# Moving two more incidence adds per hyper block from the accumulating DMA to the vector engine, with a smaller step ring

A Trainium2 kernel in raw Bass, reviewed for correctness before it was run.

## The reference

~~~python
import numpy as np
import jax
import jax.numpy as jnp
def _softmax(x, axis=-1):
    return jax.nn.softmax(x, axis=axis)
def _gelu(x):
    return jax.nn.gelu(x, approximate=True)
def _silu(x):
    return jax.nn.silu(x)
def _sigmoid(x):
    return jax.nn.sigmoid(x)
def _layernorm(x, axis=-1, eps=1e-05):
    m = jnp.mean(x, axis=axis, keepdims=True)
    v = jnp.var(x, axis=axis, keepdims=True)
    return (x - m) / jnp.sqrt(v + eps)
def _scatter_add(tgt, idx, src, axis=0):
    return tgt.at[idx].add(src)
def _segment_sum(src, seg, n):
    return jax.ops.segment_sum(src, seg, n)
kernel_name = 'mk_adj_preln_d2_adj_r2_7ed9c2'
def setup_inputs(seed: int=0):
    np.random.seed(seed)
    _w = jnp.asarray
    def _rec_inputs():
        import jax
        import jax.numpy as jnp
        _gk = jax.random.key(seed)
        x = 7.22e-05 + 1 * jax.random.normal(jax.random.fold_in(_gk, 1), (4096, 256), jnp.float32)
        _a = jax.random.bernoulli(jax.random.fold_in(_gk, 2), 0.000488281, (4096, 4096))
        _a = jnp.logical_or(_a, jnp.eye(4096, dtype=bool))
        _af = _a.astype(jnp.float32)
        _af = _af * jax.random.uniform(jax.random.fold_in(_gk, 3), (4096, 4096), jnp.float32, 0.05, 1)
        adj = _af
        return (x, adj)
    x, adj = _rec_inputs()
    def _L0_gnn_setup():
        import jax, jax.numpy as jnp
        import numpy as np
        N, NFEAT, NHID = (8192, 256, 256)
        def _gc_layer(x, adj, W):
            support = adj @ x
            h = jnp.concatenate([x, support], axis=1)
            return h @ W
        key = jax.random.key(seed)
        k1, k2, k3, k4 = jax.random.split(key, 4)
        x = jax.random.normal(k1, (N, NFEAT), dtype=jnp.float32)
        adj = jax.random.uniform(k2, (N, N), dtype=jnp.float32)
        stdv1 = 1.0 / np.sqrt(NHID)
        W1 = jax.random.uniform(k3, (2 * NFEAT, NHID), dtype=jnp.float32, minval=-stdv1, maxval=stdv1)
        W2 = jax.random.uniform(k4, (2 * NHID, NHID), dtype=jnp.float32, minval=-stdv1, maxval=stdv1)
        return {'x': x, 'adj': adj, 'W1': W1, 'W2': W2}
    _L0_gnn_all = _L0_gnn_setup()
    _L0_gnn_in = {k: v for k, v in _L0_gnn_all.items() if k in ('W1', 'W2')}
    del _L0_gnn_all
    def _L1_gnn_setup():
        import jax, jax.numpy as jnp
        import numpy as np
        N = 4096
        D = 256
        EPS = 1e-12
        key = jax.random.key(seed)
        k1, k2 = jax.random.split(key)
        cur = jax.random.normal(k1, (N, D), dtype=jnp.float32)
        incidence_m = jax.random.normal(k2, (N, N), dtype=jnp.float32)
        return {'cur': cur, 'incidence_m': incidence_m}
    _L1_gnn_all = _L1_gnn_setup()
    _L1_gnn_in = {k: v for k, v in _L1_gnn_all.items() if k in ()}
    del _L1_gnn_all
    return {'x': x, 'adj': adj, 'L0_gnn_W1': _L0_gnn_in['W1'], 'L0_gnn_W2': _L0_gnn_in['W2']}
def reference(x, adj, L0_gnn_W1, L0_gnn_W2):
    import jax
    import jax.numpy as jnp
    def _L0_gnn_ref(x, adj, W1, W2):
        import jax, jax.numpy as jnp
        import numpy as np
        N, NFEAT, NHID = (8192, 256, 256)
        def _gc_layer(x, adj, W):
            support = adj @ x
            h = jnp.concatenate([x, support], axis=1)
            return h @ W
        h = jax.nn.relu(_gc_layer(x, adj, W1))
        h = jax.nn.relu(_gc_layer(h, adj, W2))
        return h
    def _L1_gnn_ref(cur, incidence_m):
        import jax, jax.numpy as jnp
        import numpy as np
        N = 4096
        D = 256
        EPS = 1e-12
        mask = incidence_m > 0
        head = jax.lax.stop_gradient(mask.astype(incidence_m.dtype))
        head = head / jnp.maximum(jnp.sqrt(jnp.sum(head * head, axis=-1, keepdims=True)), EPS)
        inc = incidence_m + head
        edge_fea = inc @ cur
        edge_degree = jnp.sum(inc, axis=-1, keepdims=True)
        return edge_fea / edge_degree
    h = jnp.maximum(_layernorm(x, axis=-1), 0.0)
    x = x + _L0_gnn_ref(h, adj, L0_gnn_W1, L0_gnn_W2)
    h = jnp.maximum(_layernorm(x, axis=-1), 0.0)
    x = x + _L1_gnn_ref(h, adj)
    return x
_drawn_inputs = setup_inputs
def setup_inputs(seed=0):
    import zlib
    import numpy as np
    out = dict(_drawn_inputs(seed))
    spreads = {}
    factors = {}
    for name, (base, spread) in spreads.items():
        noise = np.random.default_rng([zlib.crc32(name.encode()), seed]).standard_normal(out[name].shape)
        drawn = base * np.exp(spread * noise) if base else spread * noise
        out[name] = jnp.asarray(drawn.astype(out[name].dtype))
    for name, factor in factors.items():
        out[name] = (out[name] * factor).astype(out[name].dtype)
    return out
~~~

## The kernel before

This version passed the check below.

Parts that the change does not touch are left out, as marked.

~~~python
import concourse.bass as bass
from concourse import mybir
from contextlib import ExitStack
P = 128
N = 4096
D = 256
K = D // P
BW = 512
NB = N // BW
IT = BW // P
CT = 2
CW = CT * BW
NC = N // (P * CT)
RING, RING_MORE = 4, 4
HI_RING = 4
LO_RING, LO_MORE = 2, 2
LN_EPS = 1e-5
NORM_EPS = 1e-12
GRAPH_1, GRAPH_2, HYPER = range(3)
WA_1, WB, WA_2 = range(3)
HI, LO = range(2)
WHOLE = range(1, NC, 4)
WHOLE_FIRST = range(3 * NC // 8, NC - NC // NB)
ADDED = range(1, NC, 2)
ADD_RING = 4
LO_LAG = 3
TAKE = 1
MAKE = 3
SPLIT_MADE, SPLIT_MADE_HI = 5, 7
STATS, ROOT, RSTD = 5, 7, 7
NORM, SPLIT_NORM = 9, 9
TAKE_HYPER = 2
STATS_HYPER, ROOT_HYPER, RSTD_HYPER, NORM_HYPER, SPLIT_NORM_HYPER = 7, 7, 9, 9, 12
WA_AT = (4, 9)
FOLD = 2
COUNT, COUNT_TAKE = 10, 14
SPREAD, FETCH, STORE_OUT = 1, 3, 11
FINISH = 9
LN_STEPS = 6
LN_HEAD = NB // 2
HEAD_RING = 4
HEAD_CHUNKS = NC // NB
def gnn_kernel(nc, adj_t, x_rows, x_cols, w, out, h_mem, g_mem, x1_mem, rn_mem, rd_mem):
    f32, f32r = mybir.dt.float32, mybir.dt.float32r
    ALU, ACT = mybir.AluOpType, mybir.ActivationFunctionType
    with ExitStack() as ctx:
        def sb(name, shape, dt=f32, where=ctx):
            return where.enter_context(nc.sbuf_tensor(name, shape, dt))
        def sem(name):
            return ctx.enter_context(nc.semaphore(name))
        with ExitStack() as graph_only:
            g_lo_1 = sb("g_lo1", [P, N // P, D], f32r, graph_only)
        with ExitStack() as head_only:
            h_head = sb("h_head", [P, 2, HEAD_RING, CW], f32r, head_only)
        raw_more = sb("raw_more", [P, RING_MORE, CW])
        lo_more = sb("lo_more", [P, LO_MORE, CW], f32r)
        step_more = sb("step_more", [P, CW])
        rd_row = sb("rd_row", [P, CW])
        g_lo = [sb("g_lo0", [P, N // P, D], f32r), g_lo_1]
        with ExitStack() as head_only:
            x_all = sb("x_all", [P, NB, IT, D], f32, head_only)
        with ExitStack() as graph_only:
            g_hi_1 = sb("g_hi1", [P, N // P, D], f32r, graph_only)
        g_whole = sb("g_whole", [P, N // P, D])
        g_hi = [sb("g_hi0", [P, N // P, D], f32r), g_hi_1]
        raw = sb("raw", [P, RING, CW])
        hi = sb("hi", [P, HI_RING, CW], f32r)
        lo = sb("lo", [P, LO_RING, CW], f32r)
        with ExitStack() as graph_only:
            w_hi = sb("w_hi", [P, 3, K, D], f32r, graph_only)
            w_lo = sb("w_lo", [P, 3, K, D], f32r, graph_only)
            h_old = sb("h_old", [P, 2, BW], f32r, graph_only)
        step_added = sb("step_added", [P, ADD_RING, CW])
        xblk = sb("xblk", [P, K, BW])
        nat = sb("nat", [P, IT, D])
        acc = sb("acc", [P, CW])
        ident = sb("ident", [P, P])
        ones = sb("ones", [P, 2])
        ones_r = sb("ones_r", [P, 2], f32r)
        stats = sb("stats", [P, 2 * IT, 6])
        mv = sb("mv", [P, 2 * IT, 2])
        nmean2 = sb("nmean2", [P, 2 * IT])
        var = sb("var", [P, 2 * IT])
        root = sb("root", [P, 2 * IT])
        quot = sb("quot", [P, 2 * IT])
        rstd = sb("rstd", [P, 2 * IT])
        shift = sb("shift", [P, 2 * IT])
        cnt = sb("cnt", [P, N // P])
        rsum = sb("rsum", [P, N // P])
        col_a = sb("col_a", [P, N // P])
        col_b = sb("col_b", [P, N // P])
        rn = sb("rn", [P, N // P])
        rdeg = sb("rdeg", [P, N // P])
        with ExitStack() as early:
            h_new = sb("h_new", [P, 2, K, BW], f32r, early)
            count_fold = sb("count_fold", [P, BW], f32r, early)
        rn_row = sb("rn_row", [P, 2, BW])
        acc_late = sb("acc_late", [P, CW])
        row = sb("row", [N // P, 4 * P])
        acc_end = [nat[:, :, :].rearrange("p t d -> p (t d)"), acc_late[:, :]]
        folded = [count_fold[:, :], acc_late[:, 0:BW]]
        main = ctx.enter_context(nc.psum_tensor("main", [P, 2, K, BW], f32))
        turned = ctx.enter_context(nc.psum_tensor("turned", [P, K, BW], f32))
        made = ctx.enter_context(nc.psum_tensor("made", [P, IT, D], f32))
        made_of = [made[:, :, :], main[:, 1, :, :].rearrange("p k (t d) -> p (k t) d", d=D)]
        raw_full = [sem(f"raw_full{r}") for r in range(RING + RING_MORE)]
        inc_ready = sem("inc_ready")
        inc_added = [sem(f"inc_added{r}") for r in range(ADD_RING)]
        hi_ready = sem("hi_ready")
        lo_ready = sem("lo_ready")
        acc_step = sem("acc_step")
        fold_ready = sem("fold_ready")
        chunk_done = sem("chunk_done")
        h_hi_ready = sem("h_hi_ready")
        h_lo_ready = sem("h_lo_ready")
        h_stored = sem("h_stored")
        h_loaded = sem("h_loaded")
        h_used = sem("h_used")
        turned_done = sem("turned_done")
        head_stored = [sem(f"head_stored{s}") for s in range(HEAD_RING)]
        w_read = sem("w_read")
        made_done = sem("made_done")
        g_hi_ready = sem("g_hi_ready")
        g_lo_ready = sem("g_lo_ready")
        x_loaded = [sem(f"x_loaded{i}") for i in range(LN_HEAD)]
        normed = sem("normed")
        g_stored = sem("g_stored")
        g_loaded = [sem(f"g_loaded{b}") for b in range(NB)]
        xblk_loaded = sem("xblk_loaded")
        xblk_ready = sem("xblk_ready")
        xblk_stored = sem("xblk_stored")
        out_stored = sem("out_stored")
        ln_step = sem("ln_step")
        quot_ready = sem("quot_ready")
        var_ready = sem("var_ready")
        root_ready = sem("root_ready")
        rstd_ready = sem("rstd_ready")
        w_loaded = [sem(f"w_loaded{n}") for n in range(4)]
        w_hi_ready = sem("w_hi_ready")
        w_lo_ready = sem("w_lo_ready")
        cols_done = sem("cols_done")
        cols_taken = sem("cols_taken")
        cols_step = sem("cols_step")
        norm_root = sem("norm_root")
        row_turned = sem("row_turned")
        row_ready = sem("row_ready")
        row_stored = sem("row_stored")
        rn_loaded = [sem(f"rn_loaded{s}") for s in range(2)]
        rd_loaded = sem("rd_loaded")
        product = sem("product")
        const_step = sem("const_step")
        ones_ready = sem("ones_ready")
        stats_seen = sem("stats_seen")
        block_seen = sem("block_seen")
        block = ctx.enter_context(nc.Block())
        def blocks(eng, one):
            for layer in (GRAPH_1, GRAPH_2, HYPER):
                for b in range(2):
                    if layer or b:
                        one(NB * layer + b, layer, b, b)
                with eng.Fori(1, NB // 2) as pair:
                    for half in range(2):
                        b = 2 * pair + half
                        one(b + NB * layer, layer, b, half)
        def head_chunks(b):
            return range(b * HEAD_CHUNKS, (b + 1) * HEAD_CHUNKS) if b >= 0 else range(0)
        def head_part(part, b):
            return h_head[:, part, b % HEAD_RING, :]
        def is_first(q):
            return isinstance(q, int) and q == 0
        def is_at(q, number):
            return isinstance(q, int) and q == number
        def before(q, layer, b):
            if isinstance(b, int) and b == 0:
                return layer - 1, NB - 1
            return layer, b - 1
        def tiles(b):
            return bass.ds(b * IT, IT)
        W_ORDER = [(1, WB), (0, WA_1), (2, WA_2), (3, WB)]
        w_raw = [xblk[:, n, :].rearrange("p (k d) -> p k d", k=K) for n in range(2)]
        w_raw += [nat[:, 2 * n:2 * n + 2, :] for n in range(2)]
        def whole(q, layer, c):
            return layer == HYPER and c in (WHOLE_FIRST if is_at(q, 2 * NB) else WHOLE)
        def split_list(q, layer):
            return [c for c in range(NC) if not whole(q, layer, c)]
        def splits(q, layer, c):
            here = sum(not whole(q, layer, a) for a in range(c))
            if layer != HYPER or is_at(q, 2 * NB):
                return q * NC + here
# ... lines 190 to 196 left out
        def ring_of(layer):
            return RING + RING_MORE if layer == HYPER else RING
        def raw_at(layer, c):
            r = c % ring_of(layer)
            return raw[:, r, :] if r < RING else raw_more[:, r - RING, :]
        def wait_raw(eng, q, layer, c):
            ring = ring_of(layer)
            loads = 16 * (c // ring + 1)
            if layer != HYPER:
                eng.wait_ge(raw_full[c % ring], q * (16 * NC // ring) + loads)
            else:
                if c % ring < RING:
                    loads += 2 * NB * (16 * NC // RING)
                eng.wait_ge(raw_full[c % ring], (q - 2 * NB) * (16 * NC // ring) + loads)
        def lo_ring(layer):
            return LO_RING + LO_MORE if layer == HYPER else LO_RING
        def lo_at(q, layer, c):
            r = slot(q, layer, c, lo_ring(layer))
            return lo[:, r, :] if r < LO_RING else lo_more[:, r - LO_RING, :]
        def lo_free(q, layer, c):
            n = split_list(q, layer).index(c)
# ... lines 218 to 221 left out
            return last_of_slot(q, layer, c, lo_ring(layer))
        def by_dma(q, c):
            return not is_at(q, 2 * NB) and c in ADDED
        def sums(q, c):
            here = sum(not by_dma(q, a) for a in range(c))
            if is_at(q, 2 * NB):
                return here
            return (q - (2 * NB + 1)) * (NC - len(ADDED)) + NC + here
        def added(q, c):
            return (q - (2 * NB + 1)) * (16 * len(ADDED) // ADD_RING) + 16 * (ADDED.index(c) // ADD_RING + 1)
        def add_slot(c):
            return ADDED.index(c) % ADD_RING
        def wait_inc(eng, q, c):
            if by_dma(q, c):
                eng.wait_ge(inc_added[add_slot(c)], added(q, c))
            else:
                eng.wait_ge(inc_ready, sums(q, c + 1))
        def last_of_slot(q, layer, c, ring):
# ... lines 240 to 247 left out
        def _(sp):
# ... lines 249 to 255 left out
            def load(q, layer, b, c):
                if is_first(q) and c < RING:
                    return
                new = is_at(q, 2 * NB) and RING <= c < RING + RING_MORE
                back = RING if is_at(q, 2 * NB) and c < RING else ring_of(layer)
                old_q, old_layer, old_c = chunk_before(q, layer, c, back)
                if new:
                    sp.wait_ge(chunk_done, q * NC)
                elif whole(old_q, old_layer, old_c):
                    sp.wait_ge(chunk_done, old_q * NC + (old_c + 1))
                else:
                    sp.wait_ge(hi_ready, splits(old_q, old_layer, old_c + 1))
                    sp.wait_ge(lo_ready, splits(old_q, old_layer, old_c + 1))
# ... lines 269 to 285 left out
        def _(pool):
# ... lines 287 to 293 left out
            def load_h(q, layer, b, k):
                if not (is_first(q) and k == 0):
                    pool.wait_ge(h_used, q * K + k)
                pool.dma_start(h_old[:, :, :].bitcast(f32), h_mem[layer, b, k, :, :, :]).then_inc(h_loaded, 16)
# ... lines 298 to 305 left out
            def load_x_cols(b):
                if not is_at(b, 0):
                    pool.wait_ge(made_done, b + 2 * NB)
                load_xblk(x_cols[b, :, :])
# ... lines 310 to 385 left out
            def last(b, half):
                q = b + 2 * NB
                for c in ADDED:
                    add_chunk(q, c)
                    if c == SPREAD and not is_at(b, NB - 1):
                        pool.wait_ge(acc_step, q * NC)
                        spread(rn_row[:, 1 - half, :], rn_mem, b + 1, rn_loaded[1 - half])
                    if c == FETCH:
                        if is_at(b, 1):
                            store_row(2, rd_mem)
                            pool.wait_ge(made_done, 3 * NB)
                        fetch(b - 1)
                    if c == STORE_OUT:
                        store_out(b - 1)
            last(1, 1)
# ... lines 401 to 408 left out
        def _(act):
# ... lines 410 to 436 left out
            def after_graph_1(c, q, b, half):
                if c == TAKE:
                    act.wait_ge(chunk_done, q * NC)
                    if not is_at(q, 1):
                        act.wait_ge(h_stored, (q - 1) * 16)
                        act.wait_ge(made_done, q + (NB - 1))
# ... lines 443 to 446 left out
            def after_graph_2(c, q, b, half):
                late = is_at(q, 2 * NB)
                if c == (ROOT_HYPER if late else ROOT):
                    ln_root(q - NB + LN_HEAD, IT)
                if c == (NORM_HYPER if late else NORM):
                    act.wait_ge(rstd_ready, q - NB + LN_HEAD)
                    if is_at(q, NB + 1):
                        act.wait_ge(cols_done, NB)
                    else:
                        act.wait_ge(g_lo_ready, q + (NB - 1))
                        act.wait_ge(g_stored, (q - (NB + 1)) * 16)
# ... lines 458 to 462 left out
                    g_hi_from(nat[:, :, :], g_hi[0], b)
            def after_counts(c, q, dest, b):
                if c == COUNT_TAKE:
                    act.wait_ge(cols_done, q)
                    nc.scalar.activation(dest[:, tiles(b)], turned[:, 0, 0:2 * IT:2], ACT.Copy).then_inc(cols_taken, 1)
            def take_row(number):
                act.wait_ge(row_turned, number)
                if number > 1:
                    act.wait_ge(row_stored, 16 * (number - 1))
                nc.scalar.activation(row[:, 0:P], turned[0:N // P, 0, 0:P], ACT.Copy).then_inc(row_ready, 1)
            def split_chunk(q, layer, c):
                if layer == HYPER:
                    wait_inc(act, q, c)
                else:
                    wait_raw(act, q, layer, c)
                if not (is_first(q) and c < HI_RING):
                    act.wait_ge(chunk_done, last_of_slot(q, layer, c, HI_RING))
                nc.scalar.activation(hi[:, slot(q, layer, c, HI_RING), :], raw_at(layer, c), ACT.Copy
                                     ).then_inc(hi_ready, 1)
            act.wait_ge(const_step, 2)
            nc.scalar.activation(ones_r[:, :], ones[:, :], ACT.Copy).then_inc(ones_ready, 1)
            split_w(0)
            ln_root(1, 2 * IT)
            head_norm(0)
            for b in range(NB):
                head_h(b)
                if b + 1 < NB:
                    head_norm(b + 1)
                for c in head_chunks(b - 1):
                    split_chunk(0, GRAPH_1, c)
                if b % 2 == 0 and b + 2 < NB:
                    ln_root(b // 2 + 2, 2 * IT)
                if b < 2:
                    split_w(b + 1)
                head_g(b)
            split_w(3)
            for c in head_chunks(NB - 1):
                split_chunk(0, GRAPH_1, c)
            def one(q, layer, b, half):
                for c in range(NC):
                    if not whole(q, layer, c):
                        split_chunk(q, layer, c)
                    if not is_first(q):
                        was, last_b = before(q, layer, b)
                        if was == GRAPH_1:
                            after_graph_1(c, q, last_b, 1 - half)
                            after_counts(c, q, cnt, last_b)
                        if was == GRAPH_2:
                            after_graph_2(c, q, last_b, 1 - half)
                            after_counts(c, q, rsum, last_b)
                    if is_at(q, NB) and c == NC - 1:
                        act.wait_ge(cols_step, 1)
                        nc.scalar.activation(col_b[:, :], col_a[:, :], ACT.Sqrt).then_inc(norm_root, 1)
                    if is_at(q, NB + 1) and c == 5:
                        take_row(1)
                    if is_at(q, 2 * NB + 1) and c == 3:
                        take_row(2)
            blocks(act, one)
        @block.vector
        def _(dve):
            def lo_of(dest, value, high, relu=False):
                if relu:
                    return nc.vector.scalar_tensor_tensor(out=dest, in0=value, scalar=0.0, in1=high.bitcast(f32),
                                                          op0=ALU.max, op1=ALU.subtract)
                return nc.vector.tensor_tensor(dest, value, high.bitcast(f32), ALU.subtract)
            def split_w(n):
                dve.wait_ge(w_hi_ready, n + 1)
                lo_of(w_lo[:, W_ORDER[n][1], :, :], w_raw[n], w_hi[:, W_ORDER[n][1], :, :]).then_inc(w_lo_ready, 1)
            def ln_sums(sources, at=0):
                for t, source in enumerate(sources):
                    ins = nc.vector.bn_stats(stats[:, at + t, :], source)
                return ins
            def ln_stats(sums, n, width):
                step = (n - 1) * LN_STEPS
                sums.then_inc(ln_step, 1)
                dve.wait_ge(ln_step, step + 1)
                dve.sem_inc(stats_seen, 1)
                for t in range(width):
                    ins = nc.vector.bn_aggr(mv[:, t, :], stats[:, t, :])
                ins.then_inc(ln_step, 1)
                dve.wait_ge(ln_step, step + 2)
                nc.vector.tensor_scalar(var[:, 0:width], mv[:, 0:width, 1], LN_EPS, None, ALU.add
                                        ).then_inc(var_ready, 1)
                nc.vector.tensor_scalar(nmean2[:, 0:width], mv[:, 0:width, 0], -2.0, None, ALU.mult
                                        ).then_inc(ln_step, 1)
            def ln_rstd(n, width):
                step = (n - 1) * LN_STEPS
                part = slice(0, width)
                dve.wait_ge(root_ready, n)
                nc.vector.reciprocal(quot[:, part], root[:, part]).then_inc(ln_step, 1)
                dve.wait_ge(ln_step, step + 4)
                nc.vector.tensor_tensor(quot[:, part], quot[:, part], var[:, part], ALU.mult).then_inc(ln_step, 1)
                dve.wait_ge(ln_step, step + 5)
                nc.vector.tensor_tensor(quot[:, part], quot[:, part], root[:, part], ALU.add).then_inc(ln_step, 1)
                dve.wait_ge(ln_step, step + 6)
                nc.vector.reciprocal(quot[:, part], quot[:, part]).then_inc(quot_ready, 1)
                dve.wait_ge(quot_ready, n)
                nc.vector.tensor_scalar(rstd[:, part], quot[:, part], 2.0, None, ALU.mult)
                nc.vector.tensor_tensor(shift[:, part], quot[:, part], nmean2[:, part], ALU.mult
                                        ).then_inc(rstd_ready, 1)
            def head_sums(b):
                return ln_sums([x_all[:, b, t, :] for t in range(IT)], b % 2 * IT)
            def head_h(b):
                dve.wait_ge(h_hi_ready, b + 1)
                lo_of(head_part(LO, b).rearrange("p (k n) -> p k n", k=K), turned[:, :, :],
                      head_part(HI, b).rearrange("p (k n) -> p k n", k=K)).then_inc(h_lo_ready, 1)
            def head_g(b):
                dve.wait_ge(g_hi_ready, b + 1)
                lo_of(g_lo[0][:, tiles(b), :], made_of[b % 2], g_hi[0][:, tiles(b), :]).then_inc(g_lo_ready, 1)
            def sum_chunk(q, layer, c):
                chunk = raw_at(layer, c)
                if not (is_first(q) and c == 0):
                    dve.wait_ge(acc_step, q * NC + c)
                dest = acc[:, :]
                if c == NC - 1:
                    dest = acc_end[layer]
                    if not is_first(q):
                        dve.wait_ge(cols_done, q)
                    if is_at(q, NB):
                        dve.wait_ge(h_stored, 16 * NB)
                if layer == GRAPH_1 and c == 0:
                    ins = nc.vector.tensor_scalar(dest, chunk, 0.0, None, ALU.is_gt)
                elif layer == GRAPH_1:
                    ins = nc.vector.scalar_tensor_tensor(out=dest, in0=chunk, scalar=0.0, in1=acc[:, :],
                                                         op0=ALU.is_gt, op1=ALU.add)
                elif c == 0:
                    ins = nc.vector.tensor_copy(dest, chunk)
                else:
                    ins = nc.vector.tensor_tensor(dest, acc[:, :], chunk, ALU.add)
                ins.then_inc(acc_step, 1)
            def fold(q, was):
                dve.wait_ge(acc_step, q * NC)
                nc.vector.tensor_tensor(folded[was], acc_end[was][:, 0:BW], acc_end[was][:, BW:CW],
                                        ALU.add).then_inc(fold_ready, 1)
            def split_chunk(q, layer, c):
                if not (is_first(q) and c < LO_RING):
                    dve.wait_ge(chunk_done, lo_free(q, layer, c))
                dve.wait_ge(hi_ready, splits(q, layer, c + 1))
                lo_of(lo_at(q, layer, c), raw_at(layer, c),
                      hi[:, slot(q, layer, c, HI_RING), :]).then_inc(lo_ready, 1)
            def step_at(q, c):
                if by_dma(q, c):
                    return step_added[:, add_slot(c), :]
                if is_at(q, 2 * NB):
                    return acc[:, :] if c % 2 == 0 or c < RING else step_more[:, :]
                return acc[:, :] if c % 4 == 0 else step_more[:, :]
            def incidence(q, c, half):
                scale = rn_row[:, half, :].rearrange("p (a n) -> p a n", a=1).broadcast_to([P, CT, BW])
                if is_at(q, 2 * NB) and c == 0:
                    dve.wait_ge(acc_step, q * NC)
                elif is_at(q, 2 * NB) and c == RING + 1:
                    dve.wait_ge(chunk_done, q * NC)
                elif is_at(q, 2 * NB) and c <= RING:
                    dve.wait_ge(inc_ready, sums(q, c))
                elif not by_dma(q, c):
                    dve.wait_ge(inc_ready, sums(q, c) - 1)
                elif is_at(q, 2 * NB + 1) and ADDED.index(c) < ADD_RING:
                    dve.wait_ge(h_used, 2 * NB * K)
                else:
                    dve.wait_ge(inc_added[add_slot(c)], added(q, c) - 16)
                nc.vector.scalar_tensor_tensor(
                    out=step_at(q, c).rearrange("p (t n) -> p t n", t=CT),
                    in0=raw_at(HYPER, c).rearrange("p (t n) -> p t n", t=CT), scalar=0.0, in1=scale,
                    op0=ALU.is_gt, op1=ALU.mult).then_inc(acc_step, 1)
            def add_incidence(q, c):
                dve.wait_ge(acc_step, q * NC + (c + 1))
                nc.vector.tensor_tensor(raw_at(HYPER, c), raw_at(HYPER, c), step_at(q, c),
                                        ALU.add).then_inc(inc_ready, 1)
            def behind(q, layer, c):
                early = is_at(q, 2 * NB)
                old_q, _, old_c = chunk_before(q, layer, c, 1)
                if not (early and c <= RING) and not by_dma(old_q, old_c):
                    add_incidence(old_q, old_c)
                lag = LO_LAG
                if early:
                    lag = 1 if c <= RING else 2
                old_q, old_layer, old_c = chunk_before(q, layer, c, lag)
                if early and c == RING + 1:
                    return
                if old_layer == HYPER and not whole(old_q, old_layer, old_c):
                    split_chunk(old_q, old_layer, old_c)
            def after_graph_1(c, q, b, half):
                if c == TAKE:
                    dve.wait_ge(h_hi_ready, q + NB)
                    lo_of(h_new[:, LO, :, :], main[:, half, :, :], h_new[:, HI, :, :],
                          relu=True).then_inc(h_lo_ready, 1)
                if c == SPLIT_MADE:
                    if is_at(q, 1):
                        for ring in head_stored:
                            dve.wait_ge(ring, 32 * NB // HEAD_RING)
                    dve.wait_ge(g_hi_ready, q + NB)
                    lo_of(g_lo[1][:, tiles(b), :], made[:, :, :], g_hi[1][:, tiles(b), :]).then_inc(g_lo_ready, 1)
            def after_graph_2(c, q, b, half):
                if c == (TAKE_HYPER if is_at(q, 2 * NB) else TAKE):
                    dve.wait_ge(chunk_done, q * NC)
                    dve.wait_ge(xblk_loaded, (q - NB) * 16)
                    nc.vector.scalar_tensor_tensor(out=xblk[:, :, :], in0=main[:, half, :, :], scalar=0.0,
                                                   in1=xblk[:, :, :], op0=ALU.max, op1=ALU.add
                                                   ).then_inc(xblk_ready, 1)
                late = is_at(q, 2 * NB)
                if c == (STATS_HYPER if late else STATS):
                    dve.wait_ge(made_done, q + NB)
                    ln_stats(ln_sums([made[:, t, :] for t in range(IT)]), q - NB + LN_HEAD, IT)
                if c == (RSTD_HYPER if late else RSTD):
                    ln_rstd(q - NB + LN_HEAD, IT)
                if c == (SPLIT_NORM_HYPER if late else SPLIT_NORM):
                    dve.wait_ge(g_hi_ready, q + NB)
                    lo_of(g_lo[0][:, tiles(b), :], nat[:, :, :], g_hi[0][:, tiles(b), :]).then_inc(g_lo_ready, 1)
            def after_hyper(q, half):
                dve.wait_ge(chunk_done, q * NC)
                dve.wait_ge(rd_loaded, (q - 2 * NB) * 16)
                scale = rd_row[:, 0:BW].rearrange("p (a n) -> p a n", a=1).broadcast_to([P, K, BW])
                result = nat[:, :, :].rearrange("p t d -> p (t d)").rearrange("p (k n) -> p k n", k=K)
                nc.vector.tensor_tensor(result, main[:, half, :, :], scale, ALU.mult).then_inc(product, 1)
                dve.wait_ge(product, q - 2 * NB)
                dve.wait_ge(xblk_loaded, (q - NB) * 16)
                nc.vector.tensor_tensor(xblk[:, :, :], result, xblk[:, :, :], ALU.add).then_inc(xblk_ready, 1)
            def norms():
                dve.wait_ge(norm_root, 1)
                nc.vector.reciprocal(rn[:, :], col_b[:, :]).then_inc(cols_step, 1)
                dve.wait_ge(cols_step, 2)
                nc.vector.tensor_tensor(rn[:, :], rn[:, :], col_a[:, :], ALU.mult).then_inc(cols_step, 1)
                dve.wait_ge(cols_step, 3)
                nc.vector.tensor_tensor(rn[:, :], rn[:, :], col_b[:, :], ALU.add).then_inc(cols_step, 1)
                dve.wait_ge(cols_step, 4)
                nc.vector.tensor_scalar(rn[:, :], rn[:, :], 0.5, NORM_EPS, ALU.mult, ALU.max).then_inc(cols_step, 1)
                dve.wait_ge(cols_step, 5)
                nc.vector.reciprocal(rn[:, :], rn[:, :]).then_inc(cols_step, 1)
            def degrees():
                dve.wait_ge(cols_taken, 2 * NB)
                nc.vector.tensor_tensor(col_a[:, :], cnt[:, :], rn[:, :], ALU.mult).then_inc(cols_step, 1)
                dve.wait_ge(cols_step, 7)
                nc.vector.tensor_tensor(col_a[:, :], col_a[:, :], rsum[:, :], ALU.add).then_inc(cols_step, 1)
                dve.wait_ge(cols_step, 8)
                nc.vector.reciprocal(rdeg[:, :], col_a[:, :]).then_inc(cols_step, 1)
            def head_chunk(c):
                wait_raw(dve, 0, GRAPH_1, c)
                sum_chunk(0, GRAPH_1, c)
                split_chunk(0, GRAPH_1, c)
            dve.wait_ge(x_loaded[0], 16)
            head_sums(0)
            ln_stats(head_sums(1), 1, 2 * IT)
            ln_rstd(1, 2 * IT)
            split_w(0)
            for b in range(NB):
                chunks = head_chunks(b - 1)
                stats_now = b % 2 == 0 and b + 2 < NB
                head_h(b)
                for c in chunks[:1]:
                    head_chunk(c)
                if stats_now:
                    dve.wait_ge(x_loaded[b // 2 + 1], 16)
                    dve.wait_ge(normed, b + 2)
                    head_sums(b + 2)
                    ln_stats(head_sums(b + 3), b // 2 + 2, 2 * IT)
                for c in chunks[1:]:
                    head_chunk(c)
                if stats_now:
                    ln_rstd(b // 2 + 2, 2 * IT)
                if b < 2:
                    split_w(b + 1)
                head_g(b)
            split_w(3)
            for c in head_chunks(NB - 1):
                head_chunk(c)
            def one(q, layer, b, half):
                for c in range(NC):
                    wait_raw(dve, q, layer, c)
                    if layer == HYPER:
                        if c == 0:
                            loads = 1 if isinstance(b, int) else None
                            if loads:
                                dve.wait_ge(rn_loaded[half], 16)
                            else:
                                dve.wait_ge(rn_loaded[half], (b - half) * 8 + 16)
                        if is_at(q, 2 * NB) and 0 < c <= RING:
                            add_incidence(q, c - 1)
                        incidence(q, c, half)
                        behind(q, layer, c)
                    else:
                        sum_chunk(q, layer, c)
                        split_chunk(q, layer, c)
                    if not is_first(q):
                        was, last_b = before(q, layer, b)
                        if was == GRAPH_1:
                            after_graph_1(c, q, last_b, 1 - half)
                        if was == GRAPH_2:
                            after_graph_2(c, q, last_b, 1 - half)
                        if was != HYPER and c == FOLD:
                            fold(q, was)
                        if was == HYPER and c == FINISH:
# ... lines 754 to 763 left out
            for c in range(NC - LO_LAG, NC):
                if not whole(3 * NB - 1, HYPER, c):
                    split_chunk(3 * NB - 1, HYPER, c)
            after_hyper(3 * NB, 1)
        @block.tensor
        def _(pe):
# ... lines 770 to 804 left out
            def sum_columns(q, was):
                pe.wait_ge(fold_ready, q)
                if not is_at(q, 1):
                    pe.wait_ge(cols_taken, q - 1)
                if is_at(q, NB + 1):
# ... lines 810 to 834 left out
            def products(q, layer, b, half, c):
                ends = c == NC - 1
                if whole(q, layer, c):
# ... lines 838 to 840 left out
                    for s in range(CT):
                        for f in range(K):
                            ins = nc.tensor.matmul(main[:, half, f, :],
                                                   g_whole[:, c * CT + s, f * P:(f + 1) * P],
                                                   raw_at(layer, c)[:, s * BW:(s + 1) * BW],
                                                   start=c + s == 0, stop=ends and s == CT - 1)
                else:
                    pe.wait_ge(hi_ready, splits(q, layer, c + 1))
                    pe.wait_ge(lo_ready, splits(q, layer, c + 1))
# ... lines 850 to 874 left out
            def one(q, layer, b, half):
                if not is_at(q, 1):
                    if layer == GRAPH_1 or is_at(q, NB) or is_at(q, NB + 1):
                        pe.wait_ge(h_lo_ready, q + (NB - 1))
                    else:
                        pe.wait_ge(xblk_ready, q - (NB + 1))
                if isinstance(b, int) and b == 0:
# ... lines 882 to 898 left out
def kernel(x, adj, L0_gnn_W1, L0_gnn_W2):
# ... lines 900 to 912 left out
    ins = [nc.dram_tensor(name, a.shape, f32, kind="ExternalInput").ap() for name, a in arrays.items()]
    out = nc.dram_tensor("out", (NB, P, K * BW), f32, kind="ExternalOutput").ap()
    h_mem = nc.dram_tensor("h_mem", (2, NB, K, P, 2, BW), f32, kind="Internal").ap()
    g_mem = nc.dram_tensor("g_mem", (NB, P, IT, D), f32, kind="Internal").ap()
    x1_mem = nc.dram_tensor("x1_mem", (NB, P, K * BW), f32, kind="Internal").ap()
    rn_mem = nc.dram_tensor("rn_mem", (NB, BW), f32, kind="Internal").ap()
    rd_mem = nc.dram_tensor("rd_mem", (NB, BW), f32, kind="Internal").ap()
# ... lines 920 to 923 left out
~~~

## The change

In the hypergraph layer, half of the chunks of each block after the first had their incidence term added by an accumulating DMA. This version takes chunks 1 and 9 off that path, so that six of the sixteen chunks use the DMA and the vector engine adds the other ten. The ring of step buffers for the DMA shrinks from four to three, so that six adds still divide evenly over it. The vector engine's two step buffers alternate by the count of its own chunks, and the spread of the next norm row moves to the first chunk that the DMA still handles.

~~~diff
--- before.py
+++ after.py
@@ -20,10 +20,10 @@
 WA_1, WB, WA_2 = range(3)
 HI, LO = range(2)
 WHOLE = range(1, NC, 4)
 WHOLE_FIRST = range(3 * NC // 8, NC - NC // NB)
-ADDED = range(1, NC, 2)
-ADD_RING = 4
+ADDED = [c for c in range(1, NC, 2) if c % (NC // 2) != 1]
+ADD_RING = 3
 LO_LAG = 3
 TAKE = 1
 MAKE = 3
 SPLIT_MADE, SPLIT_MADE_HI = 5, 7
@@ -33,9 +33,9 @@
 STATS_HYPER, ROOT_HYPER, RSTD_HYPER, NORM_HYPER, SPLIT_NORM_HYPER = 7, 7, 9, 9, 12
 WA_AT = (4, 9)
 FOLD = 2
 COUNT, COUNT_TAKE = 10, 14
-SPREAD, FETCH, STORE_OUT = 1, 3, 11
+SPREAD, FETCH, STORE_OUT = 3, 3, 11
 FINISH = 9
 LN_STEPS = 6
 LN_HEAD = NB // 2
 HEAD_RING = 4
@@ -604,9 +604,9 @@
                 if by_dma(q, c):
                     return step_added[:, add_slot(c), :]
                 if is_at(q, 2 * NB):
                     return acc[:, :] if c % 2 == 0 or c < RING else step_more[:, :]
-                return acc[:, :] if c % 4 == 0 else step_more[:, :]
+                return acc[:, :] if sum(not by_dma(q, a) for a in range(c)) % 2 == 0 else step_more[:, :]
             def incidence(q, c, half):
                 scale = rn_row[:, half, :].rearrange("p (a n) -> p a n", a=1).broadcast_to([P, CT, BW])
                 if is_at(q, 2 * NB) and c == 0:
                     dve.wait_ge(acc_step, q * NC)
~~~

## The check

The check is the build for the chip, then a run in the instruction-level simulator with its race detector on. The run must end, and the outputs must be finite and agree with the reference within bounds. The ways it can end:

A. it passes
B. a data race: two accesses to the same memory (SBUF, PSUM or DRAM) that nothing orders, a PSUM bank conflict among them
C. a semaphore race: a wait that different increments can meet, or an increment or clear that is not ordered with a wait and can change what the wait sees
D. deadlock or hang: instructions wait on each other for ever, whether the build finds the cycle, the simulator stops, or the run times out
E. NaN or inf turns up in an output or on the way
F. wrong values: finite, but they differ from the reference by more than the check allows
G. a read of memory that was never written or still holds another tile's data, or an access out of bounds
H. the build refuses the kernel: no space, an operand or instruction that the hardware rules do not allow, or a check of the builder such as low-precision accumulation
I. the chip stops the program with an error

## The review, before the run

**Values after the change.** `NC` is 16. `ADDED` is [3, 5, 7, 11, 13, 15]. The vector engine's own chunks after the first hyper block are 0, 1, 2, 4, 6, 8, 9, 10, 12, 14, which is ten.

**Semaphore counts, safe.**
- `added` gives 16*6//3 = 32 per block for each ring semaphore, which is two adds per slot.
- `sums` gives 10 per block after the 16 of the first.
- In `incidence`, the wait `inc_ready >= sums(q, c) - 1` needs all adds but the last. When c-1 is also a vector chunk (c = 1, 2, 9, 10), `behind` has issued exactly that many. There is no self-deadlock.

**`acc` / `step_more`, safe.** The parity rule gives 0 acc, 1 more, 2 acc, 4 more, through 14 more. Ten is even, so the next block starts on `acc`. At q=17, c=0 waits for 15 adds, which covers chunk 14 of q=16 on `acc`. Chunk 1 waits for 16, which covers chunk 15 on `step_more`.

**Pool schedule, safe.** `SPREAD`, `FETCH` and `STORE_OUT` (3, 3, 11) are all in `ADDED`. The spread still waits on `acc_step >= q * NC`, so the old `rn_row` half has been read. The row is needed only in the next block.

**First use of `step_added`, safe.** It waits on `h_used >= 2*NB*K`. Its three slots now cover only `w_hi` and `w_lo`.

**SBUF layout, the place to distrust.** The kernel overlays tensors by closing an `ExitStack` and allocating again over the freed bytes. It must overlay: without sharing, the tensors would exceed the roughly 208 KiB per partition that the Trainium skill's SBUF page calls usable. With sharing they come to about 212,688 bytes.

The overlays were sized to match exactly:
- `g_lo_1` and `h_head` are each 32768 bytes. They match `raw_more` + `lo_more` + `step_more` + `rd_row` (16384 + 8192 + 4096 + 4096).
- `w_hi` + `w_lo` + `h_old` are 6144 + 6144 + 4096 = 16384. They matched `step_added` at 4 * 4096 = 16384.

`sb("step_added", [P, ADD_RING, CW])` now takes only 12288 bytes. From the base at 172032, it ends at 184320. The next allocation, `xblk = sb("xblk", [P, K, BW])`, is 4096 bytes and lands at 184320..188416. Those are exactly the bytes of `h_old`.

**Are the lifetimes of `h_old` and `xblk` disjoint?** They are not.
- `h_old` is loaded by `load_h` twice per block through all of GRAPH_1 and GRAPH_2. The only reuse guard shown is `pool.wait_ge(h_used, q * K + k)`. The tensor engine reads it near chunks 4 and 9 (`WA_AT`).
- `xblk` holds the residual columns in GRAPH_2. `load_x_cols` waits only on `made_done` (for b = 0 it does not wait on that). The vector engine rewrites it at `TAKE` with `in1=xblk[:, :, :]`. It then feeds the transposes at `MAKE` and the x1 store.

For block q of GRAPH_2, `load_h(q, 0)` may go once chunk 9 of q-1 is done. Nothing shown makes it wait for `xblk_ready`, `made_done` or `xblk_stored`. It can therefore land on `xblk` before or during the update at chunk 1 and the transposes at chunk 3.

In the other direction, `load_x_cols(b)` waits for the transposes at chunk 3 of q = NB + b. The reads of `h_old` at chunks 4 and 9 of that block are still to come. Sharing the Pool queue does not order the two DMA writes: the Trainium skill's DMA page says that only a completion semaphore does. Some hidden Pool lines could add waits, but nothing shown keeps the two contents apart.

The race detector should report this in the second graph layer, before any output is compared. On a chip the result could be wrong values.

**Other regions.** Tensors after `xblk` move down by 4096 bytes together. The `early` overlay still matches its replacement (8192 + 2048 against 4096 + 4096 + 2048). Space shrinks, so the build should not refuse it. Shapes, dtypes and arithmetic of the adds are unchanged.

Chances: A 5%, B 84%, C 1%, D 2%, E 1%, F 4%, G 2%, H 1%, I 0%.

Forecast: B

## The result

The version failed with a data race.

~~~text
RaceCondition: Single-core race (core 0)
WRITE(h_old) without proper synchronization with prior op READ(xblk) which is DVE instruction #51, but this WRITE is only synchronized with DVE instructions through #26. The current op is SDMA packets on SWDGE queue 0 (qPoolDynamic) engines 0,1,2,3,4,5,6,7,8,9,10,11,12,13,14,15 (#4 on engine 0).
Prior Instruction I-2863 : DVE TensorTensor wait:S[w_hi_ready]>=2 out=[dt.float32r@w_lo_set:[[1536, 128], [1, 512]]] in=[dt.float32@xblk_set+512:[[1024, 128], [1, 512]], dt.float32@w_hi_set:[[1536, 128], [1, 512]]] op=AluOpType.subtract  update:S[w_lo_ready]++1
Current Instruction I-1298 :  PL DMACopy wait:S[head_stored0]>=32 out=[dt.float32@h_old_set:[[1024, 128], [1, 1024]]] in=[dt.float32@h_mem_set:[[1024, 128], [1, 1024]]] queue=qPoolDynamic mode=Copy oob_is_err=True cce_op=AluOpType.bypass single_packet=False ant_dge_precooked=False  update:S[h_loaded]+=16
~~~

## The repair

A later version passed the same check. Against the failing version:

~~~diff
--- before.py
+++ after.py
@@ -63,20 +63,20 @@
             g_hi_1 = sb("g_hi1", [P, N // P, D], f32r, graph_only)
         g_whole = sb("g_whole", [P, N // P, D])
         g_hi = [sb("g_hi0", [P, N // P, D], f32r), g_hi_1]
         raw = sb("raw", [P, RING, CW])
         hi = sb("hi", [P, HI_RING, CW], f32r)
         lo = sb("lo", [P, LO_RING, CW], f32r)
         with ExitStack() as graph_only:
             w_hi = sb("w_hi", [P, 3, K, D], f32r, graph_only)
             w_lo = sb("w_lo", [P, 3, K, D], f32r, graph_only)
-            h_old = sb("h_old", [P, 2, BW], f32r, graph_only)
         step_added = sb("step_added", [P, ADD_RING, CW])
+        h_old = sb("h_old", [P, 2, BW], f32r)
         xblk = sb("xblk", [P, K, BW])
         nat = sb("nat", [P, IT, D])
         acc = sb("acc", [P, CW])
         ident = sb("ident", [P, P])
         ones = sb("ones", [P, 2])
         ones_r = sb("ones_r", [P, 2], f32r)
         stats = sb("stats", [P, 2 * IT, 6])
         mv = sb("mv", [P, 2 * IT, 2])
         nmean2 = sb("nmean2", [P, 2 * IT])
~~~

## Why

**The cause is an address, not a semaphore.** The kernel reuses SBUF by closing an `ExitStack` and allocating over the freed bytes. Before the change, `w_hi`, `w_lo` and `h_old` took 6144 + 6144 + 4096 = 16384 bytes per partition. `step_added` with four slots covered exactly those 16384 bytes, so `xblk` began after them.

`ADD_RING = 3` makes `step_added` 12288 bytes. It now covers only `w_hi` and `w_lo`. The next allocation, `xblk = sb("xblk", [P, K, BW])`, is 4096 bytes and falls on all of `h_old`. The message shows this directly: a write to `h_old` conflicts with a read of `xblk`, two differently named tensors.

**The reader.** `xblk` is also the staging place for two raw weights: `w_raw = [xblk[:, n, :].rearrange("p (k d) -> p k d", k=K) for n in range(2)]`. The prior instruction waits on `w_hi_ready` >= 2 and reads `xblk_set+512`. That is `split_w(1)`, which reads `w_raw[1]`.

Take DVE instructions from 1, leaving out waits and `sem_inc`. Eight `bn_stats`, eight `bn_aggr`, two `tensor_scalar`, six in `ln_rstd`, then `split_w(0)` and `head_h(0)`: that makes `head_h(0)` number 26. In the rest of trip b = 0 come eight `bn_stats`, ten in `ln_stats` and six in `ln_rstd`, with no head chunk because `head_chunks(-1)` is empty. `split_w(1)` is then number 51. Both numbers agree with the message.

**The writer.** The current instruction is a Pool DMA into `h_old` from offset 0 of `h_mem`. It waits on `head_stored0` >= 32, which fits the first `load_h`, for block 0 and k = 0. That call skips the `h_used` wait through `if not (is_first(q) and k == 0):`. By the message its order reaches DVE number 26 and no further. Twenty-five DVE instructions later the raw weight is still to be read, so nothing orders the load behind that read.

**The repair.** It removes `h_old` from the `graph_only` group and allocates it after `step_added`, outside any overlay. `w_hi` + `w_lo` are 12288 bytes, which again equals `step_added` with three slots. `h_old` and `xblk` now have separate bytes. This cures the fault, since no byte is shared and no order is needed.

It also fits. The 4096 bytes saved on the ring pay for the separate `h_old`. By the declared shapes the total returns to the 212,688 bytes of the version before the change.

**Lines without a part in the fault.** The new `ADDED` list, `SPREAD` and the parity rule in `step_at` stay unchanged in the passing version. `ADD_RING = 3` stays too. It set off the slide, but it is sound once the group below it has the same size.

**Not settled.** The message reports one conflict. `h_old` and `xblk` also look live together in the second graph layer, where columns of x sit in `xblk` while `load_h` goes on. No run shows a report there.

## On a chip

It would do harm on a chip if the load of `h_old` lands before `split_w(1)` reads `xblk`: the low part of `WA_1` would be formed from bytes of h, and the weights would be wrong with no error. This rests on the allocation in the code and on the order that the tool states; how the two fall in time on a chip is not run.

## The review in hindsight

The forecast and the cause were right. The deciding step was adding up the bytes of each overlay and following the next allocation: `step_added` ends 4096 bytes earlier, and `xblk` "lands at 184320..188416. Those are exactly the bytes of `h_old`."

The place was wrong. The review wrote "The race detector should report this in the second graph layer", and looked at the uses of `xblk` in that layer alone. It never listed every use of `xblk`. The printed `w_raw` line stages two raw weights in it, and `split_w(1)` reads the second of them in the first trip of the head. The first `load_h` has no `h_used` wait and by the message is ordered behind DVE number 26 but not number 51, so the conflict comes up with that first load, before the second graph layer.

A small gap: "With sharing they come to about 212,688 bytes" is the total before the change, which the review does not say. After it the sum is 208,592.

## What to carry to other kernels

When a buffer that refills a freed region changes size, add up both sides of that overlay again. If the new tenant is smaller than the old, the next allocation can slide into the old tenant's bytes, although no line about either tensor was edited. Then list every use of the two tensors that now share bytes, staging views under other names included, and look for all those that nothing orders, the earliest first. A race report that names two different SBUF tensors is a sign of shared addresses.
